# A change to a kernel

A Trainium2 kernel in raw Bass. Each change is traced through the code before it is run; then its result is given, and at the end why.

## The inputs

The reference program's inputs, by name, type and shape:

~~~text
x: float32 [8, 512, 256]
cond_8: float32 [8, 8]
L0_cond_skill_gate: float32 [8, 256, 1024]
L0_cond_skill_up: float32 [8, 256, 1024]
L0_cond_skill_down: float32 [8, 1024, 256]
L0_cond_shared_gate: float32 [256, 1024]
L0_cond_shared_up: float32 [256, 1024]
L0_cond_shared_down: float32 [1024, 256]
L1_cond_W_base: float32 [256, 256]
L1_cond_b_base: float32 [256]
L1_cond_As: float32 [8, 16, 256]
L1_cond_Bs: float32 [8, 256, 16]
~~~

## The kernel

This version passes the check below. Parts that the changes do not touch are left out, as marked.

~~~python
from contextlib import ExitStack
import concourse.bass as bass
from concourse import mybir
ALU = mybir.AluOpType
ACT = mybir.ActivationFunctionType
AX_X = mybir.AxisListType.X
F32 = mybir.dt.float32
F32R = mybir.dt.float32r
U32 = mybir.dt.uint32
P = 128
TOP_K = 2
MOE_SCALE = 1.0 / 12
# ... lines 13 to 23 left out
def cond_resid_kernel(nc, x, cond, skill_gate, skill_up, skill_down, shared_gate, shared_up,
                      shared_down, w_base, b_base, lora_a, lora_b, out):
    B, S, H = x.shape
    E, _, I = skill_gate.shape
    R = lora_a.shape[1]
    HC = H // P
    IC = I // P
    PAIRS = IC // 2
    PW = 2 * P
    TT = S // P
    K = TOP_K * IC
    Q = B // 2
    NU = Q * PAIRS
    assert HC == 2 and TT == 4 and E * R == P and H == 256 and S == 512 and E == 8
    assert PAIRS == 4 and Q == 4
    L1_STEP = 5
    CONST_STEP = 3
    BW_STEP = 5
# ... lines 42 to 48 stand in the diff
    SEVEN = [1, 3, 5, 6, 7]
    FIRST_SEVEN = SEVEN[1:]
    WHOLE_FIRST = len(SEVEN) - len(FIRST_SEVEN)
    NS = len(SEVEN)
    HS = S // 2
    with ExitStack() as ctx:
        def sb(name, shape, dt=F32):
            return ctx.enter_context(nc.sbuf_tensor(name, shape, dt))
        def psum(name):
            return ctx.enter_context(nc.psum_tensor(name, [P, 512], F32))
        def sem(name):
            return ctx.enter_context(nc.semaphore(name))
        wide = sb("wide", [P, PAIRS, 2 * 2 * NP * P], F32R)
        sh_dn = sb("sh_dn", [P, 2 * PAIRS * 2 * H], F32R)
        xc = [sb(f"xc{n}", [P, 2 * NP * S], F32R) for n in range(2)]
        inner_s = [sb(f"inner_{n}", [P, 4, S], F32R) for n in ("hi", "lo")]
        raw01 = sb("raw01", [P, 2, 6 * PW])
# ... lines 66 to 81 left out
        prob = sb("prob", [P, B, TOP_K])
        psumk = sb("psumk", [P, B])
        rpsumk = sb("rpsumk", [P, B])
        wk = sb("wk", [P, B, TOP_K])
        wk_rest = sb("wk_rest", [P, B, TOP_K])
# ... lines 87 to 171 left out
        def ex_left(par, n_s, hl, part, n):
# ... lines 173 to 175 left out
            return ex_gu(hl, SEVEN[n_s] % PAIRS, part, c, p)
# ... lines 177 to 263 left out
        mul_done = sem("mul_done")
        inner_ready = sem("inner_ready")
        weights_ready = sem("weights_ready")
# ... lines 267 to 287 left out
        ex_s_made = sem("ex_s_made")
        ex_s_hi = sem("ex_s_hi")
        ex_s_split = sem("ex_s_split")
# ... lines 291 to 294 left out
        ex_t_ready = sem("ex_t_ready")
# ... lines 296 to 303 left out
        out_rows = out.rearrange("b (p t) h -> b p t h", t=TT)
        sk_gate = skill_gate.rearrange("e (c p) i -> e p c i", p=P)
        sk_up = skill_up.rearrange("e (c p) i -> e p c i", p=P)
        sk_down = skill_down.rearrange("e (j c p) h -> e j p c h", p=P, c=2)
        FIRST = [0, 2, 1, 3]
        FIRST_DONE = [[0, 4, 1, 5], [2, 6, 3, 7]]
        def nth(u, t):
            return 4 * u + (FIRST[t] if u == 0 else t) + 1
        def blocks(u, part, t):
            return (FIRST_DONE[part][t] if u == 0 else 8 * u + 4 * part + t) + 1
        def matrix_no(u, part):
            return 2 * (u - PAIRS) + part
        def products(u, part, n):
            return 8 * PAIRS + NP * matrix_no(u, part) + n + 1
        def rights(q, n):
            return 4 if q == 0 else 4 + NP * (q - 1) + n
# ... lines 320 to 329 stand in the diff
            return sum(2 * pr < k for pr in sevens_of(first)) + (0 if first else b * NS - WHOLE_FIRST)
        def whole(b, k, first):
            now = k - 2 * sum(2 * pr < k for pr in sevens_of(first))
            return now if first else b * (K - 2 * NS) + 2 * WHOLE_FIRST + now
        def seven_no(b, n_s):
            return b * NS + n_s - WHOLE_FIRST
        block = ctx.enter_context(nc.Block())
        @block.sync
        def _(sp):
            sg = shared_gate.rearrange("(c p) i -> p c i", p=P)
            su = shared_up.rearrange("(c p) i -> p c i", p=P)
            sd = shared_down.rearrange("(j c p) h -> j p c h", p=P, c=2)
            def load_gate_up(j):
                cols = slice(j * PW, (j + 1) * PW)
                sp.dma_start(raw_part(j % 2, GATE), sg[:, :, cols]).then_inc(sh_landed[j], 16)
# ... lines 345 to 360 stand in the diff
                sp.dma_start(routed_part(j, GATE), gate[:, :, cols]).then_inc(raw_landed[j], 16)
                sp.dma_start(routed_part(j, UP), up[:, :, cols]).then_inc(raw_landed[j], 16)
                sp.dma_start(dn_of(raw[j]), down[j]).then_inc(raw_landed[j], 16)
            def load_x_blocks(b, blk):
                rows = x[b].rearrange("(a r t) h -> r t a h", r=32, t=TT)
                for c in range(HC):
                    for g in range(4):
                        h0 = c * P + 32 * g
                        sp.dma_start(blk[32 * g:32 * (g + 1), c, :].rearrange("r (t a h) -> r t a h", t=TT, h=32),
                                     rows[:, :, :, h0:h0 + 32]).then_inc(x_landed[b % 2], 16)
            def store_xt(qn, r):
                if qn == 0:
                    sp.wait_ge(xt0_in, 2 * r + 2)
                else:
                    sp.wait_ge(xt_in, 4 * (qn - 1) + 2 * r + 2)
                for to in (xt_dram, base_dram):
# ... lines 377 to 447 left out
                    store_rights(qn)
            sp.wait_ge(right_ready, rights(Q - 1, NP))
            sp.wait_ge(right_hi, rights(Q - 1, NP))
            for r in range(2):
                sp.wait_ge(xt_stored[r], 32 * Q)
            sp.wait_ge(xt_in, 4 * (Q - 1))
            sp.dma_start(xf_first, xt_dram[0]).then_inc(x0_landed, 16)
            gate0, up0, down0 = first_expert()
            fill_slot(2, gate0, up0, down0)
            store_rights(Q - 1)
            sp.wait_ge(x_ready, 1)
            sp.wait_ge(ex_t_made, 1)
            sp.dma_start(xf_first, xt_dram[1]).then_inc(x0_landed, 16)
            sp.wait_ge(ex_t_made, 2)
            fill_slot(3, gate0, up0, down0)
            sp.wait_ge(ex_t_ready, 2)
# ... lines 464 to 470 stand in the diff
                    sp.wait_ge(o_ready, b * 2 + m + 1)
                    for g in range(4):
                        h0 = m * P + 32 * g
                        sp.dma_start(rows[:, :, :, h0:h0 + 32],
                                     o_blk[32 * g:32 * (g + 1), m, :].rearrange("r (t a h) -> r t a h", t=TT, h=32))\
                            .then_inc(out_landed, 16)
            def row(b, par, first, last):
                if not first and not last:
                    sp.wait_ge(ex_product, (b * NS - WHOLE_FIRST) * NP)
                    load_rights(b, par)
                if first:
                    sp.wait_ge(sh_mul, 4 * NU)
                    sp.wait_ge(sh_stored, 16 * (B - 2))
                    sp.dma_start(base, base_dram[b]).then_inc(base_landed, 16)
                    sp.wait_ge(sh_inner_hi, 4 * NU)
                    sp.wait_ge(sh_inner_ready, 4 * NU)
                    sp.wait_ge(c_done, 4 * (NU - PAIRS))
                    sp.wait_ge(c22_done, 2 * (NU - PAIRS))
                    sp.dma_start(a_nat, lora_a.rearrange("e r c -> (e r) c")).then_inc(layer1_landed, 16)
                    for c in range(HC):
                        sp.dma_start(b_nat[:, c, :].rearrange("p (e r) -> p e r", e=E),
                                     lora_b[:, c * P:(c + 1) * P, :].rearrange("e p r -> p e r"))\
                            .then_inc(layer1_landed, 16)
                    sp.dma_start(w_nat, w_base.rearrange("(c p) h -> p c h", p=P))\
                        .then_inc(layer1_landed, 16)
                    sp.wait_ge(sums_stored, 16)
                    sp.wait_ge(sh_down_done, 2 * NU)
# ... lines 498 to 504 stand in the diff
                    sp.wait_ge(x1_ready, b)
                    sp.wait_ge(sh_stored, 16 * B)
                    sp.dma_start(base, base_dram[b]).then_inc(base_landed, 16)
                    load_routed(b, 1, range(3, 4))
                    if not last:
                        load_routed(b + 1, 0, range(0, 1))
                    store_blocks(b - 1)
                    if not last:
                        load_routed(b + 1, 0, range(1, 2))
                        tokens(b)
                if not last:
                    load_routed(b + 1, 0, range(2, PAIRS))
                    load_routed(b + 1, 1, range(0, 2))
            def tokens(b):
                sp.wait_ge(x_ready, b + 1)
                sp.dma_start(xf, xt_dram[b + 1]).then_inc(xf_landed, 16)
# ... lines 521 to 531 left out
        def _(pool):
# ... lines 533 to 585 left out
            for u in range(NU):
# ... lines 587 to 593 left out
                if u == NU - 2:
                    pool.wait_ge(ex_t_ready, 1)
# ... lines 596 to 620 left out
            def sums_of_weights(b, n_s, b_first=False):
                s_, j = divmod(SEVEN[n_s], PAIRS)
                st = seven_no(b, n_s)
                pool.wait_ge(raw_landed[j], b * (48 * TOP_K) + 48 * (s_ + 1))
                if not (b_first and SEVEN[n_s] == FIRST_SEVEN[0]):
                    pool.wait_ge(ex_s_split, st)
                v = gu_of(raw[j]).rearrange("p g (c i) -> p g c i", c=HC)
                a11, a12 = v[:, :, 0, P:PW], v[:, :, 1, P:PW]
                a21, a22 = v[:, :, 0, 0:P], v[:, :, 1, 0:P]
                s1, s2, s3, s4 = (s_tmp[:, :, n, :] for n in (S1, S2, S3, S4))
                G.tensor_tensor(s1, a21, a22, ALU.add).then_inc(ex_s1_made, 1)
                G.tensor_tensor(s3, a11, a21, ALU.subtract)
                pool.wait_ge(ex_s1_made, 2 * st + 1)
                G.tensor_tensor(s2, s1, a11, ALU.subtract).then_inc(ex_s1_made, 1)
                pool.wait_ge(ex_s1_made, 2 * st + 2)
                G.tensor_tensor(s4, a12, s2, ALU.subtract).then_inc(ex_s_made, 1)
            def ex_c22(b, n_s):
                st = seven_no(b, n_s)
                pool.wait_ge(ex_v_done, st + 1)
                pool.wait_ge(ex_u1_done, st + 1)
                for part in (GATE, UP):
                    half = slice(part * HS, (part + 1) * HS)
                    last = G.tensor_tensor(ex_v[:, half], ex_v[:, half], ex_u1[:, half], ALU.add)
                last.then_inc(ex_c22_done, 1)
            def row(b, first, last):
                if first:
                    add_shared(Q - 1)
                    pool.wait_ge(sh_stored, 16 * B)
                    sums_of_weights(b, 1, True)
                else:
                    sums_of_weights(b, 1)
                    ex_c22(b, 0)
# ... lines 653 to 660 stand in the diff
                ex_c22(b, 4)
            row(0, True, False)
            with pool.Fori(1, B - 1) as i:
                row(i, False, False)
            row(B - 1, False, True)
        @block.tensor
        def _(pe):
            PASSES = [(0, 0), (0, 1), (1, 0)]
            def product(dst, left_, right_, start, stop, adds=False):
                for n, (a, b) in enumerate(PASSES):
                    last = pe.matmul(dst, left_[a], right_[b], start=start and n == 0,
                                     stop=stop and n == len(PASSES) - 1, skip_group_check=adds)
                return last
            def output(j, part, t, bank):
                for c in range(HC):
                    last = product(ring[bank][:], [left(j, hl, part, BLOCKS_A[t // 2][c]) for hl in range(2)],
                                   [right(0, hl, BLOCKS_B[c][t % 2]) for hl in range(2)], c == 0, c == HC - 1)
# ... lines 678 to 712 left out
            def outputs(u, part):
                for t in range(4):
# ... lines 715 to 718 left out
                    elif u == 1:
# ... lines 720 to 723 left out
            def matrix(u, part):
# ... lines 725 to 727 left out
                for n, (bank, a, b, opens) in enumerate(PRODUCTS):
# ... lines 729 to 735 left out
                    elif n in (1, 2):
# ... lines 737 to 740 left out
                    elif n == 3:
# ... lines 742 to 745 left out
                    elif n in (4, 5):
# ... lines 747 to 783 left out
                    outputs(u, GATE)
                    shared_down_part(u - 1, 0)
                    outputs(u, UP)
                    shared_down_part(u - 1, 1)
                else:
                    matrix(u, GATE)
                    shared_down_part(u - 1, 0)
                    matrix(u, UP)
                    shared_down_part(u - 1, 1)
            def project(par, k, dst, part):
                j, p = k % IC // 2, k % 2
                for c in range(HC):
                    last = product(dst[:], [ex_gu(hl, j, part, c, p) for hl in range(2)],
                                   [x_cur(par, hl)[:, c * S:(c + 1) * S] for hl in range(2)],
                                   c == 0, c == HC - 1)
                return last
            def seven_products(b, par, k, n_s, first):
                st = seven_no(b, n_s)
                for n, (bank, a_, b_, opens) in enumerate(PRODUCTS):
                    if n == 1 and first:
                        pe.wait_ge(ex_t_ready, 1)
                    if n < 3 and k // 2 - 1 in sevens_of(first):
                        pe.wait_ge([ex_mul, ex_c_done, ex_c_done][n], [3 * st - 2, 2 * st - 1, 2 * st][n])
                    elif n == 0:
                        pe.wait_ge(gelu_done, whole(b, k - 1, first))
                    elif n == 1:
                        pe.wait_ge(mul_done, whole(b, k - 1, first))
                    elif n == 2:
                        pe.wait_ge(mul_done, whole(b, k, first))
                    elif n == 3:
                        pe.wait_ge(ex_copied, 2 * st + 1)
                    elif n in (4, 5):
                        pe.wait_ge(ex_copied, 2 * st + n - 3)
                    else:
                        pe.wait_ge(ex_v_done, st + 1)
                    for part in (GATE, UP):
                        last = product(ring[bank][:, part * HS:(part + 1) * HS],
                                       [ex_left(par, n_s, hl, part, a_) for hl in range(2)],
                                       [ex_right(par, hl, b_) for hl in range(2)],
                                       opens and part == GATE and n != 3, True, True)
                    last.then_inc(ex_product, 1)
            def down_chunk(k, first):
                return 1 - k % 2 if k // 2 in sevens_of(first) else k % 2
            def down(b, k, first):
                j, p = k % IC // 2, down_chunk(k, first)
                pe.wait_ge(inner_ready, b * K + k + 1)
                for m in range(HC):
                    last = product(ps_acc[m][:], [ex_dn(hl, j, p, m) for hl in range(2)],
                                   [v[:, k % 4, :] for v in inner_s], k == 0, k == K - 1)
                    if k == K - 1 and m < HC - 1:
# ... lines 834 to 849 left out
            def down_last():
                b = B - 1
                def one(m, k, hl_w, hl_x):
                    return pe.matmul(ps_acc[m][:], ex_dn(hl_w, k % IC // 2, down_chunk(k, False), m), inner_s[hl_x][:, k % 4, :],
                                     start=False, stop=k == K - 1 and (hl_w, hl_x) == (0, 1))
                for m in range(HC):
                    for k in (K - 2, K - 1):
                        pe.wait_ge(inner_hi, b * K + k + 1)
                        one(m, k, 0, 0)
                        one(m, k, 1, 0)
                        pe.wait_ge(inner_ready, b * K + k + 1)
# ... lines 861 to 897 left out
            def row(b, par, first, steps=range(K)):
                for k in steps:
# ... lines 900 to 903 left out
                    if k % 2 == 0:
                        pe.wait_ge(weights_ready, b * (TOP_K * PAIRS) + k // 2 + 1)
                    if k // 2 in sevens_of(first):
                        if k % 2 == 0:
                            seven_products(b, par, k, SEVEN.index(k // 2), first)
# ... lines 909 to 913 left out
                    behind_seven = k // 2 - 1 in sevens_of(first) or (k < 2 and not first)
                    st = seventh(b, k, first)
                    if behind_seven:
                        if k % 2 == 0:
                            pe.wait_ge(ex_mul, 3 * st - 2)
                    elif k >= 2:
                        pe.wait_ge(gelu_done, whole(b, k - 1, first))
                    elif k == 0:
# ... lines 922 to 925 left out
                    if behind_seven:
                        pe.wait_ge(ex_c_done, 2 * st - 1 + k % 2)
                    elif k >= 2:
# ... lines 929 to 937 left out
                    if k == 1 and not first:
                        down(b - 1, K - 2, False)
                        down(b - 1, K - 1, False)
                    if k == 2:
                        pe.wait_ge(acc0_out, 2 * Q)
                    if k >= 2 and k // 2 - 1 not in sevens_of(first):
                        down(b, k - 2, first)
                    elif k > 2 and k % 2 == 1:
# ... lines 946 to 958 left out
            with pe.Fori(0, (B - 2) // 2) as i:
                row(i * 2 + 1, 1, False, range(TURN_STEP, K))
                row(i * 2 + 2, 0, False)
                row(i * 2 + 3, 1, False, range(TURN_STEP))
            row(B - 1, 1, False, range(TURN_STEP, K))
# ... lines 964 to 966 left out
        def _(act):
# ... lines 968 to 974 left out
            def split_sums(j):
                act.wait_ge(s_made, j + 1)
                act.wait_ge(product_done, 8 * (j + 1))
                take_hi(lefts(j, 0, slice(0, 2), S2, S1 + 1), s_tmp).then_inc(left_hi, 1)
# ... lines 979 to 997 left out
            def split_routed_gu(b, s, j, freed, count):
                act.wait_ge(raw_landed[j], b * (48 * TOP_K) + 48 * (s + 1))
# ... lines 1000 to 1003 left out
            def split_routed(b, s, j, seven, freed, count):
                act.wait_ge(raw_landed[j], b * (48 * TOP_K) + 48 * (s + 1))
# ... lines 1006 to 1079 left out
            split_sums(0)
            for u in range(1, NU):
# ... lines 1082 to 1129 left out
                if q == 0:
                    split_sums(u)
# ... lines 1132 to 1149 left out
            def split_sums_w(b, par, n_s, b_first):
                st = seven_no(b, n_s)
                act.wait_ge(ex_s_made, st + 1)
                if not b_first or SEVEN[n_s] > FIRST_SEVEN[1]:
                    act.wait_ge(ex_product, (st - 1) * NP)
                take_hi(sums_w(par, n_s, 0), s_tmp).then_inc(ex_s_hi, 1)
            def ex_copy_out(b, k, n_s, first):
                st = seven_no(b, n_s)
                if first and SEVEN[n_s] == FIRST_SEVEN[0]:
                    act.wait_ge(turned_w, 1)
                    act.wait_ge(a_ready, 1)
                elif SEVEN[n_s] == L1_STEP // 2 + 1:
                    act.wait_ge(o_ready, b * 2)
                for n, to, bank in ((0, ring[1][:], 0), (1, ex_v, 2)):
                    act.wait_ge(ex_product, st * NP + n + 1)
                    if n == 0:
                        if k // 2 - 1 in sevens_of(first):
# ... lines 1167 to 1172 left out
            def ex_copy_u1(n_s, b):
                st = seven_no(b, n_s)
                act.wait_ge(ex_product, st * NP + 4)
                nc.scalar.copy(ex_u1, ring[1][:]).then_inc(ex_u1_done, 1)
            def ex_gelu_of(b, k, n_s, first):
                st = seven_no(b, n_s)
                act.wait_ge(ex_product, st * NP + 5)
                act.wait_ge(mul_done, whole(b, k, first))
                gelu_of(gelu[0][:, 0:HS], ring[0][:, 0:HS]).then_inc(ex_gelu, 1)
                act.wait_ge(ex_c_done, 2 * st + 1)
                gelu_of(gelu[0][:, HS:S], ex_c12[:, 0:HS]).then_inc(ex_gelu, 1)
                act.wait_ge(ex_c_done, 2 * st + 2)
                act.wait_ge(ex_c22_done, st + 1)
                gelu_of(gelu[1].rearrange("p (t n) -> p t n", t=2), ex_c2[:, :, 0:HS]).then_inc(ex_gelu, 1)
            def ex_inner_hi(b, k, n_s):
                st = seven_no(b, n_s)
                for i in range(2):
                    act.wait_ge(ex_mul, 3 * st + 2 + i)
# ... lines 1191 to 1197 stand in the diff
                    if pr >= 2 * PAIRS:
                        if not last:
                            split_routed(b + 1, 0, pr - 2 * PAIRS, seven, down_done, b * K + 2 * pr - 6)
                    elif pr >= PAIRS:
                        split_routed(b, 1, pr - PAIRS, seven, down_done, b * K + 2 * pr - 6)
                    elif first:
                        split_routed(b, 0, pr, seven, product_done, products(NU - PAIRS + pr, UP, NP - 1))
                    else:
                        split_routed(b, 0, pr, seven, down_done, b * K + 2 * pr - 6)
                def split_sums(n_s):
                    if n_s < NS:
                        split_sums_w(b, par, n_s, first)
                    elif not last:
                        split_sums_w(b + 1, 1 - par, n_s - NS, False)
                def fold_hi():
                    act.wait_ge(w_eff_done, b + 1)
                    take_hi(w_eff_s[0], w_eff[:]).then_inc(w_eff_hi, 1)
                for k in range(K):
                    if k // 2 in sevens_of(first):
                        if k % 2 == 0:
                            n_s = SEVEN.index(k // 2)
                            if k // 2 - 1 in sevens_of(first):
                                ex_inner_hi(b, k - 2, n_s - 1)
# ... lines 1221 to 1232 stand in the diff
                    act.wait_ge(gate_done, whole(b, k, first) + 1)
                    if k < 2 and first:
                        act.wait_ge(sh_mul, 4 * (NU - 1) + k + 1)
                    elif k // 2 - 1 in sevens_of(first) or k < 2:
                        act.wait_ge(ex_mul, 3 * seventh(b, k, first))
                    else:
                        act.wait_ge(mul_done, whole(b, k - 1, first))
# ... lines 1240 to 1247 stand in the diff
                        if not first:
                            act.wait_ge(fold_done, b)
                        nc.scalar.activation(bw_s[0], b_t[:], ACT.Identity, scale=coef_now[:, par, TOP_K:TOP_K + 1])\
                            .then_inc(bw_hi, 1)
                    act.wait_ge(mul_done, whole(b, k, first) + 1)
                    if k >= 4 or not first:
                        act.wait_ge(down_done, b * K + k - 3)
                    else:
                        act.wait_ge(sh_down_done, 2 * NU - 1 + k // 2)
                    take_hi(inner_s[0][:, k % 4, :], inner[k % 2]).then_inc(inner_hi, 1)
                    if k == 1 and not first:
# ... lines 1259 to 1264 stand in the diff
                        act.wait_ge(layer1_landed, 6 * 16)
                        act.wait_ge(product_done, products(NU - 1, UP, NP - 1))
                        act.wait_ge(rights_stored, 32 * (Q - 1))
                        take_hi(a_s[0], a_nat).then_inc(a_hi, 1)
                    if k == X_STEP and not last:
                        act.wait_ge(xf_landed, b * 16 + 16)
                        if first:
                            act.wait_ge(sums_stored, 16)
                            take_hi(x_cur(1, 0), xf).then_inc(x_hi, 1)
                        else:
                            act.wait_ge(ex_product, (b * NS - WHOLE_FIRST) * NP)
                            take_hi(x_cur(1 - par, 0)[:, HS:S], xf[:, HS:S]).then_inc(x_hi, 1)
            row(0, 0, True, False)
            with act.Fori(0, (B - 2) // 2) as i:
                row(i * 2 + 1, 1, False, False)
                row(i * 2 + 2, 0, False, False)
# ... lines 1281 to 1285 left out
        def _(dve):
# ... lines 1287 to 1293 left out
            def split_sums(j):
                dve.wait_ge(left_hi, LEFT_SUMS[j])
                take_lo(lefts(j, 1, slice(0, 2), S2, S1 + 1), s_tmp, lefts(j, 0, slice(0, 2), S2, S1 + 1))\
                    .then_inc(left_ready, 1)
# ... lines 1298 to 1302 left out
                if qn > 0 and n in (B11, B21, B22):
                    take_lo(both(right(qn, 1, n)), src, both(right(qn, 0, n))).then_inc(right_ready, 1)
                else:
                    take_lo(right(qn, 1, n), src, right(qn, 0, n)).then_inc(right_ready, 1)
            def turn_x(qn, r):
                dve.wait_ge(x_landed[r], 16 + 128 * qn)
                if qn > 1:
                    dve.wait_ge(right_hi, rights(qn - 1, NP))
                    dve.wait_ge(right_ready, rights(qn - 1, NP))
                dve.wait_ge(xt_stored[r], 32 * qn)
                blk = x_blk1 if qn == 1 and r == 1 else x_blk
                for c in range(HC):
                    V.transpose(xt(r, c), blk[:, c, :]).then_inc(xt_in, 1)
            def split_sums_x(to, b):
                dve.wait_ge(ex_t_hi, b + 1)
                take_lo(to[1], t_tmp, to[0]).then_inc(ex_t_ready, 1)
            def split_routed(b, s, j, seven):
                dve.wait_ge(weights_hi, b * (TOP_K * PAIRS) + PAIRS * s + j + 1)
                if seven:
                    take_lo(but_a21(ex_all(1, j)), but_a21(raw[j]), but_a21(ex_all(0, j))).then_inc(weights_ready, 1)
                else:
                    take_lo(ex_all(1, j), raw[j], ex_all(0, j)).then_inc(weights_ready, 1)
            def mul_block(u, t, bank):
                dve.wait_ge(sh_gelu, nth(u, t))
                dve.wait_ge(product_done, blocks(u, UP, t))
                if u > 0:
                    dve.wait_ge(sh_inner_hi, 4 * (u - 1) + t + 1)
                V.tensor_tensor(i_t[t], g_t[t], ring[bank][:], ALU.mult).then_inc(sh_mul, 1)
            def sums(u, part):
                m = matrix_no(u, part)
                dve.wait_ge(product_done, products(u, part, 2))
                dve.wait_ge(copied, 2 * m + 2)
                V.tensor_tensor(v57, ring[3][:], v57, ALU.add).then_inc(v_done, 1)
                dve.wait_ge(product_done, products(u, part, 3))
                V.tensor_tensor(u1, ring[1][:], u1, ALU.add).then_inc(u1_done, 1)
            def off_diagonals(u, part):
                m = matrix_no(u, part)
                dve.wait_ge(u1_done, m + 1)
# ... lines 1341 to 1383 left out
            def route_weights():
# ... lines 1385 to 1389 left out
                V.tensor_tensor(prob[:], expd[:, :, 0:TOP_K],
                                rtotal[:].unsqueeze(2).to_broadcast([P, B, TOP_K]), ALU.mult)\
# ... lines 1392 to 1397 left out
                V.tensor_tensor(wk[:], prob[:], rpsumk[:].unsqueeze(2).to_broadcast([P, B, TOP_K]),
# ... lines 1399 to 1402 left out
                V.scalar_tensor_tensor(out=coef[:, :, 0:TOP_K], in0=wk[:], scalar=MOE_SCALE, in1=wk_rest[:],
                                       op0=ALU.mult, op1=ALU.add).then_inc(coef_done, 1)
                dve.wait_ge(lora_w_landed, 16 * E)
                V.tensor_scalar(coef[:, :, TOP_K], lora_w[:], LORA_SCALE, None, ALU.mult).then_inc(coef_done, 1)
# ... lines 1407 to 1426 left out
            split_sums(0)
            for u in range(1, NU):
# ... lines 1429 to 1431 left out
                if q > 0:
                    sums(u, GATE)
# ... lines 1434 to 1451 left out
                if u == PAIRS:
                    split_sums(PAIRS - 1)
# ... lines 1454 to 1468 left out
                if q > 0:
                    sums(u, UP)
# ... lines 1471 to 1477 left out
                else:
# ... lines 1479 to 1484 left out
                    if u < PAIRS - 1:
                        split_sums(u)
# ... lines 1487 to 1504 left out
            def layer1_sum(b):
                dve.wait_ge(base_landed, b * 16 + 16)
                for m in range(HC):
                    if m < HC - 1:
                        dve.wait_ge(sum_done, b + 1)
                    else:
                        dve.wait_ge(down_done, b * K + K)
# ... lines 1512 to 1516 left out
            def fold_lo(b):
                dve.wait_ge(w_eff_hi, b + 1)
                take_lo(w_eff_s[1], w_eff[:], w_eff_s[0]).then_inc(w_eff_ready, 1)
            def turn_output(b):
                dve.wait_ge(out_landed, b * 128)
                dve.wait_ge(o_t_done, b * 2 + 2)
                V.transpose(stage[:, 0, :], post[:, 0:2 * S]).then_inc(o_ready, 2)
            def split_sums_w(b, par, n_s):
                dve.wait_ge(ex_s_hi, seven_no(b, n_s) + 1)
                take_lo(sums_w(par, n_s, 1), s_tmp, sums_w(par, n_s, 0)).then_inc(ex_s_split, 1)
            def ex_inner(par, s, to, g, up):
                V.scalar_tensor_tensor(out=to, in0=g, scalar=coef_now[:, par, s:s + 1], in1=up,
                                       op0=ALU.mult, op1=ALU.mult).then_inc(ex_mul, 1)
            def inner_rest(b, k):
                dve.wait_ge(inner_hi, b * K + k + 2)
                at = slice(k % 4, k % 4 + 2)
                take_lo(inner_s[1][:, at, :], inner_both, inner_s[0][:, at, :]).then_inc(inner_ready, 2)
# ... lines 1534 to 1540 stand in the diff
                    inner_rest_of(b, k - 2, 0)
                dve.wait_ge(ex_product, st * NP + 3)
                dve.wait_ge(ex_copied, 2 * st + 2)
# ... lines 1544 to 1551 stand in the diff
                dve.wait_ge(ex_product, st * NP + 6)
                dve.wait_ge(ex_u1_done, st + 1)
                V.tensor_tensor(ex_c12, ring[2][:], ex_u1, ALU.add).then_inc(ex_c_done, 1)
                dve.wait_ge(ex_product, st * NP + 7)
                V.tensor_tensor(ex_c21, ring[3][:], ex_u1, ALU.add).then_inc(ex_c_done, 1)
                dve.wait_ge(ex_gelu, 3 * st + 2)
                dve.wait_ge(ex_c_done, 2 * st + 1)
                ex_inner(par, s, inner[0][:, HS:S], gelu[0][:, HS:S], ex_c12[:, HS:S])
                dve.wait_ge(ex_gelu, 3 * st + 3)
                dve.wait_ge(ex_c_done, 2 * st + 2)
                dve.wait_ge(ex_mul, 3 * st + 2)
# ... lines 1563 to 1569 stand in the diff
                        split_routed(b, pr // PAIRS, pr % PAIRS, pr in sevens_of(first))
                    elif not last:
                        split_routed(b + 1, 0, pr - 2 * PAIRS, pr - 2 * PAIRS in SEVEN)
                def split_sums(n_s):
                    if n_s < NS:
                        split_sums_w(b, par, n_s)
                    elif not last:
                        split_sums_w(b + 1, 1 - par, n_s - NS)
                def fold_sum():
                    dve.wait_ge(fold_done, b + 1)
                    dve.wait_ge(w_id_done, HC)
                    V.tensor_tensor(w_eff[:], ps_misc[0][:], w_id[:], ALU.add).then_inc(w_eff_done, 1)
                def rest_of_x():
                    dve.wait_ge(x_hi, b + 2)
                    cols = slice(0, 2 * S) if first else slice(HS, S)
                    take_lo(x_cur(1 - par, 1)[:, cols], xf[:, cols], x_cur(1 - par, 0)[:, cols]).then_inc(x_ready, 1)
                for k in range(K):
# ... lines 1587 to 1602 stand in the diff
                    dve.wait_ge(gelu_done, whole(b, k, first) + 1)
                    dve.wait_ge(up_done, whole(b, k, first) + 1)
                    if k % 2 == 0 and not (k == 0 and first):
                        dve.wait_ge(inner_ready, b * K + k)
                    if k == 0:
                        if first:
                            dve.wait_ge(coef_done, 2)
                            V.tensor_copy(coef_now[:, 0, :], coef[:, 0, :]).then_inc(coef_ready, 1)
                        dve.wait_ge(coef_ready, b + 1)
                    if first and k < 2:
                        dve.wait_ge(sh_inner_hi, 4 * (NU - 1) + k + 1)
                    V.scalar_tensor_tensor(out=inner[k % 2], in0=gelu[k % 2], scalar=coef_now[:, par, s:s + 1],
                                           in1=ring[2 + k % 2][:], op0=ALU.mult, op1=ALU.mult)\
                        .then_inc(mul_done, 1)
                    if k == 1 and not first:
# ... lines 1618 to 1625 stand in the diff
                                               in1=bw_s[0].bitcast(F32), op0=ALU.mult, op1=ALU.subtract)\
                            .then_inc(bw_ready, 1)
                    if k == X1_LO_STEP and not first:
                        layer1_lo(b - 1)
                    if k % 2 == 1 and (k // 2 + 1 not in sevens_of(first) or (last and k + 3 == K)):
                        inner_rest(b, k - 1)
                    if k == L1_STEP and not first:
                        turn_output(b - 1)
                    if first and k == 1:
                        acc1_to_stage(Q - 1)
                    if k == CONST_STEP and first:
                        layer1_constants()
                    if k == X_STEP and not last:
                        rest_of_x()
                    if k == W_EFF_STEP:
                        fold_sum()
                    if k == COEF_STEP and not last:
# ... lines 1643 to 1654 left out
            for c in range(HC):
                if c == 0:
                    dve.wait_ge(sum_done, B)
                else:
                    dve.wait_ge(down_done, B * K)
# ... lines 1660 to 1691 left out
~~~

## The check

Each version is built for the chip and then run in the instruction-level simulator with its race detector on. The run must end, and the outputs must be finite and agree with the reference within bounds. A version can fail by a data race, a semaphore race, a deadlock, NaN or inf, wrong values, a read of memory that it has not written, or a refusal by the build. The simulator fills memory that was never written with NaN and refuses most reads of bytes that still belong to an earlier tile.

## Change 1, to the kernel above

~~~diff
--- before.py
+++ after.py
@@ -42,7 +42,7 @@
     COEF_STEP = 9
     FOLD_STEP = 8
     W_EFF_STEP = 9
-    W_EFF_LO_STEP = 10
+    W_EFF_LO_STEP = 2
     X_STEP = 8
     X1_LO_STEP = 4
     TURN_STEP = 7
@@ -320,10 +320,9 @@
         LEFT_BLOCKS = [3, 4, 6, 8]
         LEFT_SUMS = [5, 7, 9, 10]
         LAST_PARTS = [(c, slice(h * S // 2, (h + 1) * S // 2)) for c in range(2) for h in range(2)]
-        SPLIT_FIRST = {0: 2, 4: 3, 5: 4, 8: 5, 9: 6, 12: 7, 14: 8}
-        SPLIT_LATER = {0: 1, 2: 2, 4: 3, 5: 4, 8: 5, 9: 6, 12: 7, 14: 8}
-        SUMS_FIRST = {4: 1, 6: 2, 9: 3, 12: 4}
-        SUMS_LATER = {0: 0, 4: 1, 6: 2, 9: 3, 12: 4}
+        SPLIT_AT = {0: 2, 4: 3, 5: 4, 6: 5, 8: 6, 10: 7, 12: 8, 14: 9}
+        SUMS_FIRST = {4: 1, 8: 2, 9: 3, 12: 4}
+        SUMS_LATER = {0: 0, 4: 1, 8: 2, 9: 3, 12: 4}
         def sevens_of(first):
             return FIRST_SEVEN if first else SEVEN
         def seventh(b, k, first):
@@ -345,16 +344,16 @@
                 sp.dma_start(raw_part(j % 2, UP), su[:, :, cols]).then_inc(sh_landed[j], 16)
             def load_down(j):
                 sp.dma_start(raw_dn(j % 2).rearrange("p (c h) -> p c h", c=2), sd[j]).then_inc(dn_landed[j], 16)
-            def load_routed(b, s, pairs):
+            def load_routed(b, s, pairs, first=False):
                 e = sp.value_load(top_e[0:1, b, s:s + 1], min_val=0, max_val=E - 1)
                 gate = sk_gate[bass.ds(e, 1)].rearrange("e p c i -> (e p) c i")
                 up = sk_up[bass.ds(e, 1)].rearrange("e p c i -> (e p) c i")
                 down = sk_down[bass.ds(e, 1)].rearrange("e j p c h -> (e j) p c h")
                 for j in pairs:
-                    if s > 0:
-                        sp.wait_ge(weights_ready, b * (TOP_K * PAIRS) + j + 1)
-                    else:
-                        sp.wait_ge(weights_ready, b * (TOP_K * PAIRS) - PAIRS + j + 1)
+                    back, pr = (b, j) if s > 0 else (b - 1, j + PAIRS)
+                    sp.wait_ge(weights_ready, back * (TOP_K * PAIRS) + pr + 1)
+                    if pr in sevens_of(pr < PAIRS and first):
+                        sp.wait_ge(ex_s_made, seven_no(back, SEVEN.index(pr)) + 1)
                     fill_slot(j, gate, up, down)
             def fill_slot(j, gate, up, down):
                 cols = slice(j * PW, (j + 1) * PW)
@@ -464,7 +463,7 @@
             sums_place = rights_dram[0].rearrange("p (l n t) -> p l n t", l=2, n=NP)[:, :, T1:T4 + 1, :]
             sp.dma_start(sums_place, xc[0][:, 2048:4096].bitcast(F32).rearrange("p (l n t) -> p l n t", l=2, n=4))\
                 .then_inc(sums_stored, 16)
-            load_routed(0, 1, range(0, 2))
+            load_routed(0, 1, range(0, 2), True)
             def store_blocks(b):
                 rows = out[b].rearrange("(a r t) h -> r t a h", r=32, t=TT)
                 for m in range(HC):
@@ -498,7 +497,7 @@
                     sp.dma_start(sums_x_all(1).bitcast(F32).rearrange("p (l n t) -> p l n t", l=2, n=4), sums_place)\
                         .then_inc(rights_landed, 16)
                     tokens(b)
-                    load_routed(b, 1, range(2, PAIRS))
+                    load_routed(b, 1, range(2, PAIRS), True)
                     load_routed(b + 1, 0, range(0, 2))
                 else:
                     load_routed(b, 1, range(2, 3))
@@ -653,8 +652,8 @@
                 sums_of_weights(b, 2)
                 ex_c22(b, 1)
                 sums_of_weights(b, 3)
+                sums_of_weights(b, 4)
                 ex_c22(b, 2)
-                sums_of_weights(b, 4)
                 ex_c22(b, 3)
                 if not last:
                     sums_of_weights(b + 1, 0)
@@ -1191,7 +1190,6 @@
                     act.wait_ge(down_done, b * K + k + i - 3)
                     take_hi(inner_s[0][:, k % 4 + i, :], inner[i]).then_inc(inner_hi, 1)
             def row(b, par, first, last):
-                split_at = SPLIT_FIRST if first else SPLIT_LATER
                 sums_at = SUMS_FIRST if first else SUMS_LATER
                 def split_pair(pr):
                     seven = pr % (2 * PAIRS) in sevens_of(first and pr < 2 * PAIRS)
@@ -1221,12 +1219,10 @@
                             ex_copy_out(b, k, n_s, first)
                             if k in sums_at:
                                 split_sums(sums_at[k])
-                            if k in split_at:
-                                split_pair(split_at[k])
-                            if k == W_EFF_LO_STEP:
-                                fold_hi()
                             ex_copy_u1(n_s, b)
                             ex_gelu_of(b, k, n_s, first)
+                            if k in SPLIT_AT:
+                                split_pair(SPLIT_AT[k])
                             if k // 2 + 1 not in sevens_of(first):
                                 ex_inner_hi(b, k, n_s)
                         continue
@@ -1240,8 +1236,8 @@
                     gelu_of(gelu[k % 2], ring[k % 2][:]).then_inc(gelu_done, 1)
                     if k in sums_at:
                         split_sums(sums_at[k])
-                    if k in split_at:
-                        split_pair(split_at[k])
+                    if k in SPLIT_AT:
+                        split_pair(SPLIT_AT[k])
                     if k == (BW_STEP if first else 0):
                         act.wait_ge(b_t_done, 1)
                         act.wait_ge(coef_ready, b + 1)
@@ -1259,6 +1255,8 @@
                         layer1_hi(b - 1)
                     if k == L1_STEP and not first:
                         add_bias(b - 1)
+                    if k == W_EFF_STEP:
+                        fold_hi()
                     if first and k == 1:
                         acc0_to_stage(Q - 1)
                     if first and k == CONST_STEP:
@@ -1534,7 +1532,7 @@
             def inner_rest_of(b, k, i):
                 dve.wait_ge(inner_hi, b * K + k + i + 1)
                 take_lo(inner_s[1][:, k % 4 + i, :], inner[i], inner_s[0][:, k % 4 + i, :]).then_inc(inner_ready, 1)
-            def ex_seven(b, par, k, n_s, behind_seven, ends):
+            def ex_seven(b, par, k, n_s, behind_seven, sums):
                 st = seven_no(b, n_s)
                 s = k // IC
                 if behind_seven:
@@ -1544,8 +1542,10 @@
                 V.tensor_tensor(ex_v, ring[3][:], ex_v, ALU.add).then_inc(ex_v_done, 1)
                 if behind_seven:
                     inner_rest_of(b, k - 2, 1)
-                elif not ends:
+                else:
                     inner_rest(b, k - 2)
+                if sums is not None:
+                    split_sums_w(b, par, sums)
                 dve.wait_ge(ex_gelu, 3 * st + 1)
                 dve.wait_ge(inner_ready, b * K + k)
                 ex_inner(par, s, inner[0][:, 0:HS], gelu[0][:, 0:HS], ring[0][:, HS:S])
@@ -1563,7 +1563,6 @@
                 ex_inner(par, s, inner[1].rearrange("p (t n) -> p t n", t=2),
                          gelu[1].rearrange("p (t n) -> p t n", t=2), ex_c2[:, :, HS:S])
             def row(b, par, first, last):
-                split_at = SPLIT_FIRST if first else SPLIT_LATER
                 sums_at = SUMS_FIRST if first else SUMS_LATER
                 def split_pair(pr):
                     if pr < 2 * PAIRS:
@@ -1587,16 +1586,16 @@
                     s = k // IC
                     if k // 2 in sevens_of(first):
                         if k % 2 == 0:
-                            ex_seven(b, par, k, SEVEN.index(k // 2), k // 2 - 1 in sevens_of(first), last and k + 2 == K)
-                            if k == W_EFF_LO_STEP:
-                                fold_lo(b)
-                            if k in sums_at:
-                                split_sums(sums_at[k])
-                            if k in split_at and not (last and k + 2 == K):
-                                split_pair(split_at[k])
+                            ex_seven(b, par, k, SEVEN.index(k // 2), k // 2 - 1 in sevens_of(first),
+                                     sums_at.get(k))
+                            if k == W_EFF_LO_STEP and not first:
+                                fold_lo(b - 1)
+                            if k in SPLIT_AT and not (last and k + 2 == K):
+                                split_pair(SPLIT_AT[k])
                             if last and k + 2 == K:
                                 inner_rest_of(b, k, 0)
                                 inner_rest_of(b, k, 1)
+                                fold_lo(b)
                             elif k // 2 + 1 not in sevens_of(first):
                                 inner_rest(b, k)
                         continue
@@ -1618,8 +1617,8 @@
                         layer1_sum(b - 1)
                     if k in sums_at:
                         split_sums(sums_at[k])
-                    if k in split_at:
-                        split_pair(split_at[k])
+                    if k in SPLIT_AT:
+                        split_pair(SPLIT_AT[k])
                     if k == (BW_STEP if first else 0):
                         dve.wait_ge(bw_hi, b + 1)
                         V.scalar_tensor_tensor(out=bw_s[1], in0=b_t[:], scalar=coef_now[:, par, TOP_K:TOP_K + 1],
~~~

### Trace

**Step 1. The hunks in order.**
- `W_EFF_LO_STEP` goes from 10 to 2.
- One `SPLIT_AT` replaces both split tables. Pairs 8 and 9 (the next row's pairs 0 and 1) fall at k=12 and 14. In `SUMS_*`, sums 2 moves from k=6 to k=8.
- `load_routed` gains `first`, and a wait on `ex_s_made` before refilling `raw[j]`. Two calls pass True.
- Pool: `sums_of_weights(b, 4)` moves ahead of `ex_c22(b, 2)`.
- ACT: in seven steps the pair split moves behind `ex_gelu_of`. `fold_hi` moves to k=9, a whole step.
- DVE: `ends` becomes `sums`, and the sums split moves inside `ex_seven`. `fold_lo(b - 1)` runs at k=2 of the next row, plus `fold_lo(b)` at k=14 of the last.

**Step 2. Does every pair still get split once, in order, and in time?** Later rows run 0:2, 4:3, 5:4, 6:5, 8:6, 10:7, 12:8, 14:9, so pair 1 comes from k=14 of the row before. Row 0 starts with pair 2, as `SPLIT_FIRST` did. `weights_hi` and `weights_ready` count in order, and ACT and DVE use one table.
PE waits `weights_ready, b * (TOP_K * PAIRS) + k // 2 + 1`: k=6 needs pair 3 (split at 4), k=10 pair 5 (at 6), k=12 pair 6 (at 8), k=14 pair 7 (at 10), next k=0 pair 8 (at 12), next k=2 pair 9 (at 14). All are earlier. In the last row ACT skips 8 and 9 by `if not last`; DVE skips 8 by `elif not last` and 9 by `not (last and k + 2 == K)`. For pair 9, `seven` is 9 % 8 = 1 in `SEVEN` on ACT and `pr - 2 * PAIRS in SEVEN` on DVE, so they agree.

**Step 3. Do the splits overwrite weights still being read?** The freed count is `b * K + 2 * pr - 6`. Pair 9 takes slot 1, last held by pair 5 (k=10, 11), and waits bK+12, hence downs 10 and 11. Pair 5 waits bK+4, hence downs 2 and 3. The slots are protected. PE matmuls complete in program order, so a down's completion covers that pair's earlier products.

**Step 4. Can those waits starve?** At k=6, pair 5 waits bK+4; the following `ex_inner_hi(b, 6, ..)` already waits `b * K + k + i - 3`, up to bK+4. At k=10, pair 7 waits bK+8; the next ACT work, `ex_inner_hi(b, 10, ..)` heading k=12, waits up to bK+8. At k=12, bK+10 equals that of `ex_inner_hi(b, 12, ..)` heading k=14. At k=14, bK+12 equals its own `ex_inner_hi`. The four moved waits add nothing.
Pair 6 at k=8 waits bK+6, downs 4 and 5. Their `inner_rest(b, 4)` is in `ex_seven` at k=6. PE's printed k=9 waits on `ex_c_done` of an earlier seven. The line issuing those downs is left out (909–913 or 946–958).
Pair 2 at k=0 of a later row waits b*K-2, downs 12 and 13 of the row before. PE accumulates in order and runs `down(b - 1, K - 2, False)` at k=1, so they precede that; the printed waits before it need `weights_ready` of pair 8 (split at k=12 of the row before) and `ex_mul` and `ex_c_done` of the last seven. No cycle appears.

**Step 5. Is the new SP wait counted right, and can it block SP?** For s=1, `back, pr` is (b, j); for s=0 it is (b-1, j+4). The old s=0 threshold b*8-4+j+1 equals (b-1)*8+(j+4)+1.
Row 0: `load_routed(0, 1, range(0, 2), True)` has pairs 0 and 1, neither in `FIRST_SEVEN`. Pair 3 gives `seven_no(0, 1)` = 0, so `ex_s_made` ≥ 1, which is Pool's first sum. That follows `add_shared(Q - 1)` and `sh_stored, 16 * B`; no store to satisfy it stands in the printed SP row, and the staging is at ACT and DVE k=1. It does not depend on the load.
Middle row: slot 3, s=1 needs sums 1, which needs the split of sums 0 at k=0. Slot 1 for b+1 needs sums 2, released by the k=4 split. `tokens(b)` stands after it and ACT needs `xf_landed` at k=8; pair 5 is now split at k=6 and sums 2 are made without any k=8 event, so tokens arrive.
Slots 2 and 3 for b+1 need sums 3 and 4. `load_routed(b + 1, 1, range(0, 2))` needs `ex_s_made` of `sums_of_weights(b + 1, 0)`, whose source was loaded by an earlier SP line.

**Step 6. Does `ex_s_made` prove all Pool reads of `raw[j]` are over?** The increment is on s4; s3 (`a11`, `a21`) has none. Each Q7 core takes instructions in order over its own 16 partitions, and completion joins all eight, as the Trainium skill's GPSIMD Engine Reference states. So s4 complete covers s3, s1 and s2. The refill is ordered behind Pool, ACT (`weights_hi`) and DVE (`weights_ready`).

**Step 7. Pool's sums 4 before `ex_c22(b, 2)`.** Sums 4 waits for `raw_landed[3]` at b*96+96 and `ex_s_split` at `seven_no(b, 4)`, the split of sums 3 at k=9. The load behind `raw_landed[3]` waits on pair 3 (k=4) and sums 1. Neither needs `ex_c22_done` of k=10, so ACT's gelu at k=10 cannot be starved. `s_tmp` is rewritten only after `ex_s_split`, which follows both ACT's and DVE's read.

**Step 8. `sums_at.get(k)` in `ex_seven`.** Even seven steps are 2, 6, 10, 12, 14; only 12 is a key, giving 4. DVE there waits `ex_s_hi`, issued by ACT after `ex_copy_out` and before its gelus. `ex_copy_out` needs products 0 and 1 of that seven; DVE's own `ex_v` add (product 2) precedes. PE's product 3 needs `ex_copied`, and nothing here waits for a later DVE act. Destination reuse: ACT waits `ex_product, (st - 1) * NP`, unchanged. Sums 2 at k=8 still precede k=10, and sums 3 at k=9 wait for Pool, which waits for DVE's k=8 split.

**Step 9. Dropping `ends`.** It suppressed `inner_rest` only at the last k=14, where pair 6 is a seven and the `behind_seven` arm is taken. No count changes.

**Step 10. The fold.** ACT's `fold_hi` at k=9 waits `w_eff_done, b + 1` from DVE's `fold_sum` at k=9. DVE reaches it after gelu 9 and sums 3, both issued by ACT earlier in k=9; `fold_done` comes from PE's fold step 8, whose body is left out.
`fold_lo(b-1)` at k=2 waits `w_eff_hi` ≥ b. Row 0 skips it, rows 1..B-1 do rows 0..B-2, and the last does B-1 at k=14: B in total. Could PE use the low part first? Layer 1 of b-1 needs `layer1_lo(b - 1)` at `X1_LO_STEP` = 4, later in the DVE stream. `w_eff` is rewritten at k=9 of row b, after k=2. `w_eff_s[0]` is rewritten at k=9, after `add_bias(b - 1)` at k=5. PE's own `w_eff_ready` wait is left out.

**Step 11. Weighing.** No certain fault is found. The riskiest new access is the refill of `raw[j]` by SP beside Pool's sum reads, closed by `sp.wait_ge(ex_s_made, seven_no(back, SEVEN.index(pr)) + 1)`. The residual risk is a hang from the unseen placement of downs 4 and 5 or of PE's `w_eff_ready` wait. The forecast is that the version should pass.

Verdict before the run: it passes the check (chance of passing: 79 in 100).

### Result

The version failed with a data race.

~~~text
RaceCondition: Single-core race (core 0)
READ(xc1) without proper synchronization with prior op WRITE(xc1) which is Activation instruction #265, but this READ is only synchronized with Activation instructions through #264.
Prior Instruction I-5870 : ACT TensorCopy wait:S[ex_s_made]>=2 out=[dt.float32r@xc1_set+2048:[[7168, 128], [1, 1024]]] in=[dt.float32@stage_set+1024:[[2048, 128], [1, 1024]]]  update:S[ex_s_hi]++1
Current Instruction I-3231 :  PE Matmult wait:S[mul_done]>=7 out=[dt.float32@ps_ring2_set:[[512, 128], [1, 256]]] in=[dt.float32r@xc0_set+4096:[[7168, 128], [1, 256]], dt.float32r@xc1_set+2432:[[7168, 128], [1, 128]]] start_tensor_calc=True stop_tensor_calc=False tile_size=(128, 128) tile_position=(0, 0) 
~~~

## Trying a fix

ACT #265 splits `sums 2` into `xc1`: `ex_s_made`>=2 is `seven_no(0, 2)` + 1. The PE read of `xc1`+2432 waits `mul_done`>=7, which is `whole(0, 9, True)`: product 1 of k=10. That count ends with DVE's multiply of k=8, issued before its sums split there. Formerly sums 2 split at k=6 and pair 5 at k=8, so `weights_ready` implied the sums. `SPLIT_AT` takes pair 5 at 6 and `SUMS_FIRST` takes sums 2 at 8, reversing this. Later rows repeat it, also at k=2: pair 9 splits at k=14, sums 0 at the next k=0. PE needs `ex_s_split` to reach `st + 1`, covering ACT's high and DVE's low part. `seven_products` mends every row and keeps both tables; k=12 and k=14 already have `ex_mul` cover.

~~~diff
--- before.py
+++ after.py
@@ -799,4 +799,5 @@
             def seven_products(b, par, k, n_s, first):
                 st = seven_no(b, n_s)
+                pe.wait_ge(ex_s_split, st + 1)
                 for n, (bank, a_, b_, opens) in enumerate(PRODUCTS):
                     if n == 1 and first:
~~~

DVE increments `ex_s_split` after waiting `ex_s_hi`, so the new wait puts both writes before all seven products. The sums for k=2, 6, 10, 12 and 14 are split at k=0, 4, 8, 9 and 12, each before the PE step that needs them, so no printed wait closes a cycle. Later increments come from the same engine in order. The remaining risk is a second fault hidden by this one, likely around the moved fold or left-out waits. Chance of passing: 80 in 100.

The patched version passed the check.

The run bears out that PE lacked an order behind the split of the sums, and the wait on `ex_s_split` supplies it; the patched version was not run on a chip. The patch cures the fault and keeps both tables. Placed ahead of the product loop, the wait also holds back product 0, giving up its possible overlap with the split at k=2 and k=10. Whether product 0 reads sums is not printed. No run tested the k=2 gap alone. The second fault that the forecast feared did not appear.

## Why change 1 failed

The deciding rule is that engines run in parallel and only semaphores order them, as the Trainium skill's "Trainium Architecture — The Big Picture" states. A count raised by compute instructions covers the compute that precedes the increment that satisfies it on the producing queue, and nothing behind that increment. Before the change, the pair split stood behind the sums split on both ACT and DVE, so the pair's `weights_ready` carried the sums as well. A chip could therefore multiply stale or half-written sums.

The trace in hindsight. Step 8 failed: "Sums 2 at k=8 still precede k=10". It took the step number in the ACT and DVE loops as an order for PE. It checked only the reuse of the destination, not PE's first read.

Listing PE's printed waits for k=10 would have shown the gap: the one on `weights_ready` is met at k=6, and those of the first two products on gelu and multiply are met at k=8 just before the sums split. Step 2 checked the moved pairs against `weights_ready`, but not that this count had also carried the sums.

The same question finds the gap at k=2 of later rows, which no run showed by itself: up to product `n == 1` the printed gelu and multiply waits reach only `whole(b, 1, False)`, which k=0 raises just before that split; a few PE lines are left out. The wait at the head of `seven_products` in the patched version closes that too. Step 11's remaining worry, a hang, was not what occurred.

To carry over. When a change reorders two writes on one queue and a consumer waits on only one of them, recount the consumer's waits ahead of its first read of the other write to see which instruction raises each, and check that the other write still comes before at least one of those increments.
